# A change to a kernel

A Trainium2 kernel in raw Bass. Each change is traced through the code before it is run; then its result is given, and at the end why.

## The inputs

From the reference program:

~~~python
kernel_name = 'mk_xattn_ffn_d4_seqx_r4_33b433'
~~~

The reference program's inputs, by name, type and shape:

~~~text
x: float32 [2, 1024, 256]
ctx_1024: float32 [2, 77, 256]
mask_BxS2_bk0: bool [2, 77]
mask_BxS2_bf0: bool [2, 77]
mask_BxSxS2_bk0: bool [2, 1024, 77]
L0_xattn_ln_x_w: float32 [256]
L0_xattn_ln_x_b: float32 [256]
L0_xattn_ln_l_w: float32 [256]
L0_xattn_ln_l_b: float32 [256]
L0_xattn_Wq: float32 [256, 512]
L0_xattn_Wkv: float32 [256, 1024]
L0_xattn_q_scale: float32 [64]
L0_xattn_k_scale: float32 [64]
L0_xattn_Wo: float32 [512, 256]
L0_xattn_ln_o_w: float32 [256]
L0_xattn_ln_o_b: float32 [256]
L0_ffn_Wg: float32 [256, 8]
L0_ffn_W1: float32 [8, 256, 512]
L0_ffn_W2: float32 [8, 512, 256]
L1_xattn_Wq: float32 [256, 256]
L1_xattn_bq: float32 [256]
L1_xattn_Wk: float32 [256, 256]
L1_xattn_bk: float32 [256]
L1_xattn_Wv: float32 [256, 256]
L1_xattn_bv: float32 [256]
L1_xattn_Wo: float32 [256, 256]
L1_xattn_bo: float32 [256]
L1_ffn_ln1_g: float32 [256]
L1_ffn_ln1_b: float32 [256]
L1_ffn_w_qkv: float32 [256, 768]
L1_ffn_b_qkv: float32 [768]
L1_ffn_w_o: float32 [256, 256]
L1_ffn_b_o: float32 [256]
L1_ffn_ln2_g: float32 [256]
L1_ffn_ln2_b: float32 [256]
L1_ffn_gate_w: float32 [256, 8]
L1_ffn_gate_b: float32 [8]
L1_ffn_W1: float32 [8, 256, 1024]
L1_ffn_b1: float32 [8, 1024]
L1_ffn_W2: float32 [8, 1024, 256]
L1_ffn_b2: float32 [8, 256]
L2_xattn_Wq: float32 [256, 256]
L2_xattn_Wkv: float32 [512, 256]
L2_xattn_Wo: float32 [256, 256]
L2_xattn_nbias: float32 [1]
L2_ffn_gate_w: float32 [8, 256]
L2_ffn_gate_b: float32 [8]
L2_ffn_w1: float32 [8, 256, 1024]
L2_ffn_b1: float32 [8, 1024]
L2_ffn_w2: float32 [8, 1024, 256]
L2_ffn_b2: float32 [8, 256]
L3_xattn_Wq: float32 [256, 256]
L3_xattn_Wkv: float32 [512, 256]
L3_ffn_w_gate: float32 [704, 256]
L3_ffn_w_up: float32 [704, 256]
L3_ffn_w_down: float32 [256, 704]
~~~

## The kernel

This version passes the check below. Parts that the changes do not touch are left out, as marked.

~~~python
from contextlib import ExitStack
import numpy as np
import concourse.bass as bass
from concourse import mybir
ALU = mybir.AluOpType
ACT = mybir.ActivationFunctionType
AX = mybir.AxisListType
F32 = mybir.dt.float32
F32R = mybir.dt.float32r
BF16 = mybir.dt.bfloat16
I32 = mybir.dt.int32
U32 = mybir.dt.uint32
U8 = mybir.dt.uint8
P = 128
B, S, D = 2, 1024, 256
T = B * S
NT = T // P
BT = S // P
DC = D // P
KV = 77
H16, HD16 = 16, 16
GH = P // HD16
E = 8
LN_EPS = 1e-5
NEG = -1e30
class Stage:
# ... lines 27 to 38 left out
        done = self.stack.__exit__(*exc)
        Stage.retired = Stage.retired + self.semaphores
        return done
    def sb(self, name, shape, dt=F32):
        return self.stack.enter_context(self.nc.sbuf_tensor(f"{self.name}_{name}", shape, dt))
    def ps(self, name, shape, dt=F32):
        return self.stack.enter_context(self.nc.psum_tensor(f"{self.name}_{name}", shape, dt))
    def sem(self, name):
        self.semaphores.append(self.nc.alloc_semaphore(name=f"{self.name}_{name}"))
        return self.semaphores[-1]
    def block(self):
        return self.stack.enter_context(self.nc.Block())
class Core:
    def __init__(self, nc, stage):
        self.nc = nc
        self.x = stage.sb("x", [P, NT, D])
        self.xT = stage.sb("xT", [P, DC, T])
# ... lines 56 to 65 stand in the diff
    return w.rearrange("(c p) n -> p c n", p=P)
def across(w, n):
    return w.rearrange("(o n) -> o n", o=1).to_broadcast([P, n])
def tile_pairs(eng, n, body):
    for u in range(4):
        body(u, u % 2, u < 2)
    with eng.Fori(1, n // 4) as i:
        for u in range(4):
            body(4 * i + u, u % 2, False)
def load_inputs(nc, core, x, ctx):
    with Stage(nc, "load") as st:
        ctx_sb = st.sb("ctx_sb", [KV, B, D])
        turned_ps = st.ps("turned_ps", [P, B, DC, P])
        x_loaded, ctx_loaded = st.sem("x_loaded"), st.sem("ctx_loaded")
        consts, turned, copied = st.sem("consts"), st.sem("turned"), st.sem("copied")
        block = st.block()
        @block.sync
# ... lines 83 to 91 stand in the diff
            pool.memset(core.ident[:], 0.0).then_inc(consts, 1)
            pool.memset(core.head_mask[:], 1.0).then_inc(consts, 1)
            pool.wait_ge(consts, 2)
            pool.affine_select(out=core.ident[:], in_=core.ident[:], compare_op=ALU.not_equal, fill=1.0,
                               base=0, pattern=[[-1, P]], channel_multiplier=1).then_inc(consts, 1)
            pool.affine_select(out=core.head_mask[:], in_=core.head_mask[:], compare_op=ALU.is_ge, fill=0.0,
                               base=0, pattern=[[-HD16, GH]], channel_multiplier=1).then_inc(consts, 1)
# ... lines 99 to 106 stand in the diff
            pe.wait_ge(ctx_loaded, 16)
            for b in range(B):
                for c in range(DC):
                    pe.transpose(turned_ps[:, b, c, 0:KV], ctx_sb[:, b, c * P:(c + 1) * P],
                                 core.ident[0:KV, 0:KV]).then_inc(turned, 1)
# ... lines 112 to 117 left out
def store_output(nc, core, out):
    with Stage(nc, "store") as st:
        stored = st.sem("stored")
        block = st.block()
        @block.sync
        def _(sp):
            sp.dma_start(out.rearrange("b (t p) d -> p (b t) d", p=P), core.x[:]).then_inc(stored, 16)
            sp.wait_ge(stored, 16)
def layer_norm(nc, core, name, rows_out=None, second_eps=None, gain=None, shift=None,
               source=None):
    source = core.x if source is None else source
    with Stage(nc, name) as st:
# ... lines 130 to 138 left out
        affine = st.sb("affine", [P, 2, DC])
# ... lines 140 to 145 left out
        if gain is not None:
            @block.sync
            def _(sp):
                sp.dma_start(affine[:, 0, :], column(gain, DC)).then_inc(loaded, 16)
                sp.dma_start(affine[:, 1, :], column(shift, DC)).then_inc(loaded, 16)
        @block.vector
        def _(dve):
# ... lines 153 to 157 left out
            dve.tensor_tensor(diff[:], stats[:, :, 1], stats[:, :, 4], ALU.subtract).then_inc(moments, 1)
# ... lines 159 to 178 left out
            def body(t, u, first):
                if rows_out is not None:
                    dve.tensor_scalar(rows_out[:, bass.ds(t, 1), :].rearrange("p o d -> p (o d)"),
                                      source[:, bass.ds(t, 1), :].rearrange("p o d -> p (o d)"),
                                      mean[:, bass.ds(t, 1)], rstd[:, bass.ds(t, 1)],
                                      ALU.subtract, ALU.mult).then_inc(rows_done, 1)
                if not first:
                    dve.wait_ge(turned, t - 1)
                dve.tensor_scalar(hat[:, u, :], source[:, bass.ds(t, 1), :].rearrange("p o d -> p (o d)"),
                                  mean[:, bass.ds(t, 1)], factor[:, bass.ds(t, 1)],
                                  ALU.subtract, ALU.mult).then_inc(hat_done, 1)
# ... lines 190 to 194 left out
            def body(t, u, first):
                pe.wait_ge(hat_done, t + 1)
                if not first:
                    pe.wait_ge(copied, t - 1)
                for c in range(DC):
                    done = pe.transpose(hat_ps[:, u, c * P:(c + 1) * P], hat[:, u, c * P:(c + 1) * P],
                                        core.ident[:])
                done.then_inc(turned, 1)
            tile_pairs(pe, NT, body)
        @block.scalar
        def _(act):
# ... lines 206 to 212 left out
            def body(t, u, first):
                act.wait_ge(turned, t + 1)
                if gain is None:
                    act.activation(core.xT[:, :, bass.ds(t * P, P)], hat_ps[:, u, 0:D].rearrange(
                        "p (c n) -> p c n", c=DC), ACT.Copy).then_inc(copied, 1)
                    return
                for c in range(DC):
                    dst = core.xT[:, c, bass.ds(t * P, P)]
                    src = hat_ps[:, u, c * P:(c + 1) * P]
                    done = act.activation(dst, src, ACT.Identity, scale=affine[:, 0, c:c + 1],
                                          bias=affine[:, 1, c:c + 1])
                done.then_inc(copied, 1)
# ... lines 225 to 234 left out
def cross_attention(nc, core, name, wq, wk, wv, transposed, wo=None, bq=None, bk=None, bv=None, bo=None,
# ... lines 236 to 238 left out
    PARTS = B * DC
# ... lines 240 to 246 left out
    with Stage(nc, name) as st:
# ... lines 248 to 302 left out
        def at_least(eng, sem, value):
            if not (isinstance(value, int) and value <= 0):
                eng.wait_ge(sem, value)
# ... lines 306 to 427 left out
            def body(i):
                for r in range(GH):
                    score(i, r)
                    if r == 1 and not is_first(i):
                        value(2 * i - 1, 1)
                    if r == 3 and not is_first(i):
                        turn(2 * i - 1)
                    if r == 5:
                        value(2 * i, 0)
                    if r == 7:
                        turn(2 * i)
# ... lines 439 to 653 left out
        self.top = stage.sb("top", [P, choices, NT])
def gate(nc, core, name, routing, w, transposed, bias, kind, probs_out=None):
# ... lines 656 to 664 left out
        hot, top = routing.hot, routing.top
# ... lines 666 to 676 left out
        wide = [P, NT, E]
        by_quarter = score[:].rearrange("p (q j) e -> p q j e", q=4)
        def chain(eng, sem, at=0):
            count = [at]
            def after(ins):
                ins.then_inc(sem, 1)
                count[0] += 1
                eng.wait_ge(sem, count[0])
# ... lines 685 to 780 left out
        ones = st.sb("ones", [P, P])
# ... lines 782 to 786 left out
        zeros = st.sb("zeros", [E, T])
# ... lines 788 to 790 left out
        back = back_ps[:, 0:NT * E].rearrange("p (t e) -> p t e", e=E)
        count_ps = st.ps("count_ps", [P, 512])
        least_ps = st.ps("least_ps", [E, 512])
        summed, counted = st.sem("summed"), st.sem("counted")
        least_ready, least_turned = st.sem("least_ready"), st.sem("least_turned")
        turned, copied, found = st.sem("turned"), st.sem("copied"), st.sem("found")
# ... lines 797 to 866 left out
    wide = [P, NT, E]
# ... lines 868 to 871 left out
        top = routing.top[:, 0, :]
# ... lines 873 to 882 left out
            def after(ins):
                nonlocal n
                ins.then_inc(step, 1)
                n += 1
                dve.wait_ge(step, n)
# ... lines 888 to 911 left out
def head_attention(nc, core, name, spec, q_dram, k_dram, mask_dram, values, out):
    N, NU, HW, KEYS, QU = spec.n, spec.units, spec.width, spec.keys, spec.q_units
    W1 = HW + 1
    BUFS, LEAD, LAG = 4, 2, 2
# ... lines 916 to 985 left out
        def at_least(eng, sem, value):
            if not (isinstance(value, int) and value <= 0):
                eng.wait_ge(sem, value)
# ... lines 989 to 1043 left out
            def body(n, u, j):
                if not beyond(n, LEAD - 1):
                    load_max(n + LEAD - 1, (u + LEAD - 1) % BUFS)
                if not beyond(n, BUFS - 1) and not beyond(n, -1):
                    sp.wait_ge(value_done, GROUPS * n)
                    load(n + BUFS - 1, (u - 1) % BUFS)
# ... lines 1050 to 1151 left out
            def body(n, u, j):
                for i in range(NU):
                    rows = spec.chunk_rows(i // QU)
                    act.wait_ge(score_done, NU * n + i + 1)
                    at_least(act, value_done, groups_upto(n, i - PROBS))
                    if APART:
                        at_least(act, added, adds_upto(n, i - PROBS))
                    act.activation(probs[0:rows, slot(u, i), :], score_ps[0:rows, i % RING, :], ACT.Exp,
                                   scale=spec.scale).then_inc(exp_done, 1)
                    if i == LAG - 1 + len(VALUE_TIMES) and not beyond(n, -1):
                        copy(n - 1, (u - 1) % 2)
# ... lines 1163 to 1263 left out
def quad_attention(nc, core, name, q_dram, k_dram, values, q_narrow, k_narrow, out):
# ... lines 1265 to 1273 left out
    PEAKS = BT * HALVES * 2
    AHEAD = PEAKS + 8
# ... lines 1276 to 1289 left out
    number, count = {}, 0
# ... lines 1291 to 1466 left out
def output_rows(nc, core, name, spec, heads_out, wo, bo, target, norm=None, whole_rows=None):
# ... lines 1468 to 1479 left out
        rows = st.sb("rows", [P, NT if norm is not None else 1, D])
# ... lines 1481 to 1542 left out
            def after(ins):
                nonlocal n
                ins.then_inc(step, 1)
                n += 1
                dve.wait_ge(step, n)
# ... lines 1548 to 1580 left out
        whole = st.sb("whole", [P, 2, 512])
# ... lines 1582 to 1708 left out
        mask_ready, stored = st.sem("mask_ready"), st.sem("stored")
# ... lines 1710 to 1812 left out
            def after(ins):
                nonlocal n
                ins.then_inc(step, 1)
                n += 1
                dve.wait_ge(step, n)
# ... lines 1818 to 1895 left out
def fp4_weights(nc, core, name, rows_in, w_gate, w_up, w_down, gateT, upT, downT, I):
    TILES = 4
    FULL = I // P
    IC = -(-I // P)
    with Stage(nc, name) as st:
        raw = [st.sb(f"raw{k}", [P, IC, D]) for k in range(2)]
        raw_down = st.sb("raw_down", [P, DC, I])
        small, large, wide = (Fp4Scratch(st, n, w) for n, w in (("small", D), ("large", I), ("wide", FULL * D)))
# ... lines 1904 to 1910 left out
        def _(pool):
            n = 0
            def after(ins):
                nonlocal n
                ins.then_inc(pool_step, 1)
                n += 1
                pool.wait_ge(pool_step, n)
            pool.wait_ge(scaled, 1)
            for t in range(0, NT, TILES):
                part = slice(t * D, (t + TILES) * D)
# ... lines 1921 to 1945 left out
            def after(ins):
                nonlocal n
                ins.then_inc(step, 1)
                n += 1
                dve.wait_ge(step, n)
# ... lines 1951 to 1978 left out
        def _(act):
            n = 0
            for i, (src, rows, j0, blocks, dst) in enumerate(pieces):
# ... lines 1982 to 1988 left out
                act.activation(dst[0:P - tail, blocks - 1, :], turned_ps[0:P - tail, i % 2, blocks - 1, 0:rows],
                               ACT.Copy).then_inc(copied, 1)
            act.wait_ge(copied, len(pieces))
def fp4_ffn(nc, core, name, gateT, upT, downT, I):
    IC = -(-I // P)
    HI = I // 2
    with Stage(nc, name) as st:
# ... lines 1996 to 1998 left out
        hT = st.sb("hT", [P, IC, P])
# ... lines 2000 to 2002 left out
        up_ps = st.ps("up_ps", [P, 2, 512])
        h_ps = st.ps("h_ps", [P, 2, 512 // P, P])
        down_ps = st.ps("down_ps", [P, 512])
# ... lines 2006 to 2008 left out
        down_done, added = st.sem("down_done"), st.sem("added")
# ... lines 2010 to 2018 left out
        def at_least(eng, sem, value):
            if not (isinstance(value, int) and value <= 0):
                eng.wait_ge(sem, value)
# ... lines 2022 to 2024 left out
        def _(sp):
            def place(t, u, i):
                at_least(sp, gate_done, t - 1)
                sp.dma_start(xqT[:, u, :, :], core.xT[:, :, bass.ds(t * P, P)]).then_inc(x_placed[u], 16)
            tiles(sp, place)
        TILE_STEPS = 8
# ... lines 2031 to 2037 left out
        def _(dve):
            def body(t, u, i):
                base = t * TILE_STEPS
# ... lines 2041 to 2046 left out
                def after(ins):
                    nonlocal count
                    ins.then_inc(step, 1)
                    count += 1
                    dve.wait_ge(step, base + count)
# ... lines 2052 to 2060 left out
            def add(t):
                row = core.x[:, bass.ds(t, 1), :].rearrange("p o d -> p (o d)")
                dve.wait_ge(down_done, t + 1)
                dve.tensor_tensor(row, row, down_ps[:, 0:D], ALU.add).then_inc(added, 1)
# ... lines 2065 to 2068 left out
        def _(pe):
            def finish(t, u):
# ... lines 2071 to 2082 left out
                done.then_inc(down_done, 1)
            def body(t, u, i):
                pe.wait_ge(x_placed[u], 16 * (i + 1))
                at_least(pe, h_done, t)
                for w, bank in ((gateT, gate_ps), (upT, up_ps)):
                    for a in range(2):
                        for c in range(DC):
                            done = pe.matmul(bank[:, a, 0:HI], xqT[:, u, c, :], w[:, c, a * HI:(a + 1) * HI],
                                             start=(c == 0), stop=(c == DC - 1))
                done.then_inc(gate_done, 1)
                if not (isinstance(t, int) and t == 0):
                    finish(t - 1, 1 - u)
# ... lines 2095 to 2097 left out
        def _(act):
            def copy_h(t):
                act.wait_ge(h_turned, t + 1)
                at_least(act, down_done, t)
                act.activation(hT[:, 0:4, :], h_ps[:, 0, :, :], ACT.Copy)
                if IC > 5:
                    act.activation(hT[:, 4:IC - 1, :], h_ps[:, 1, 0:IC - 5, :], ACT.Copy)
                last = I - (IC - 1) * P
                act.activation(hT[0:last, IC - 1, :], h_ps[0:last, 1, IC - 5, :], ACT.Copy).then_inc(h_copied, 1)
            def body(t, u, i):
                act.wait_ge(gate_done, t + 1)
                act.activation(silu[:, u, :].rearrange("p (a n) -> p a n", a=2), gate_ps[:, :, 0:HI],
                               ACT.Silu).then_inc(silu_done, 1)
                if not (isinstance(t, int) and t == 0):
# ... lines 2112 to 2166 stand in the diff
            b1_all = st.sb("b1_all", [P, E, FC])
            b1_now = st.sb("b1_now", [P, WB, FC])
            b2_now = st.sb("b2_now", [P, WB, D])
            b1_dram = nc.dram_tensor(f"{name}_b1", [E, P, FC], F32, kind="Internal").ap()
            b1_turned, b1_copied, b1_out = st.sem("b1_turned"), st.sem("b1_copied"), st.sem("b1_out")
        block = st.block()
        def at_least(eng, sem, value):
# ... lines 2174 to 2193 stand in the diff
            if has_bias:
                sp.dma_start(b1_raw[:], b1).then_inc(b1_out, 16)
# ... lines 2196 to 2202 stand in the diff
                at_least(sp, act_done, FC * (s - WB + 1))
                sp.dma_start(w1_sb[:, u, :, :], w1[bass.ds(e, 1), :, :].rearrange(
                    "o (c p) f -> p (o c) f", p=P)).then_inc(w1_loaded[u], 16)
# ... lines 2206 to 2222 stand in the diff
            pool.wait_ge(consts, 1)
            pool.affine_select(out=lower[:], in_=ones[:], compare_op=ALU.is_ge, fill=0.0, base=-1,
# ... lines 2225 to 2251 stand in the diff
                pe.wait_ge(b1_out, 16)
                for f in range(FC):
# ... lines 2254 to 2274 stand in the diff
                pe.wait_ge(row_copied, s + 1)
                for f in range(FC):
                    at_least(pe, act_done, s * FC + f - 3)
                    for c in range(DC):
                        done = pe.matmul(up_ps[:, f % 4, 0:SLOT], w1_sb[:, u, c, f * P:(f + 1) * P],
                                         rowT[:, u % 2, c, :], start=(c == 0), stop=(c == DC - 1))
                    done.then_inc(up_done, 1)
# ... lines 2282 to 2293 stand in the diff
                    turn(s + 1, (u + 1) % WB, i + (u + 1) // WB)
                up(s, u, i)
# ... lines 2296 to 2302 stand in the diff
                act.wait_ge(b1_turned, 1)
                act.activation(b1_all[:], up_ps[:, 1, 0:FC * E].rearrange("p (f e) -> p e f", e=E),
                               ACT.Copy).then_inc(b1_copied, 1)
            if affine is not None:
                act.wait_ge(const_loaded, 32)
            def copy_rows(s, u):
# ... lines 2309 to 2318 stand in the diff
            def body(s, u, i):
                if not is_last(s):
# ... lines 2321 to 2327 stand in the diff
                    act.activation(hT[:, u % 2, f, :], up_ps[:, f % 4, 0:SLOT], func, bias=bias).then_inc(act_done, 1)
            slots(act, body)
        @block.vector
        def _(dve):
            n = 0
            def after(ins):
                nonlocal n
                ins.then_inc(step, 1)
                n += 1
                dve.wait_ge(step, n)
            if K == 2:
                dve.tensor_tensor(member[:], routing.hot[:, 0, :, :], routing.hot[:, 1, :, :],
# ... lines 2340 to 2407 stand in the diff
    with Stage(nc, "core") as top, nc.allow_non_contiguous_dma(reason="vectors of one number a partition"):
        core = Core(nc, top)
        load_inputs(nc, core, a["x"], a["ctx_1024"])
        if "L0_xattn" in stages:
            layer_norm(nc, core, "ln0x", second_eps=LN_EPS, gain=a["L0_xattn_ln_l_w"], shift=a["L0_xattn_ln_l_b"])
            spec = HeadSpec(8, 64, S + KV, 8.0, F32, 65, 65, False, 2)
            with Stage(nc, "self0") as att:
                values = att.sb("values", [P, spec.n, spec.chunks, spec.width + 1])
                heads_out = att.sb("heads_out", [P, spec.n, BT, spec.width])
                q_dram = nc.dram_tensor("l0_queries", [1, spec.n, spec.width, S], F32, kind="Internal").ap()
# ... lines 2418 to 2425 left out
        if "L0_ffn" in stages:
            with Stage(nc, "moe0") as moe:
                rows = moe.sb("rows", [P, NT, D])
                layer_norm(nc, core, "ln0f", rows_out=rows)
                routing = Routing(moe, 1)
                probs = moe.sb("probs", [P, NT, E])
                chosen = moe.sb("chosen", [P, NT, E])
# ... lines 2433 to 2439 stand in the diff
            cross_attention(nc, core, "x1", a["L1_xattn_Wq"], a["L1_xattn_Wk"], a["L1_xattn_Wv"], False,
                            wo=a["L1_xattn_Wo"], bq=a["L1_xattn_bq"], bk=a["L1_xattn_bk"], bv=a["L1_xattn_bv"],
                            bo=a["L1_xattn_bo"], key_mask=a["mask_BxS2_bf0"])
        if "L1_ffn" in stages:
            with Stage(nc, "l1f") as keep:
                rows = keep.sb("rows", [P, NT, D])
                layer_norm(nc, core, "ln1f", rows_out=rows, second_eps=LN_EPS, gain=a["L1_ffn_ln1_g"],
                           shift=a["L1_ffn_ln1_b"])
# ... lines 2448 to 2460 left out
                hats = keep.sb("hats", [P, NT, D])
                layer_norm(nc, core, "ln1g", rows_out=hats, gain=a["L1_ffn_ln2_g"], shift=a["L1_ffn_ln2_b"], source=rows)
                add_rows(nc, core, "add1", rows)
# ... lines 2464 to 2470 stand in the diff
            layer_norm(nc, core, "ln2x")
            wkv = a["L2_xattn_Wkv"]
            cross_attention(nc, core, "x2", a["L2_xattn_Wq"], wkv[0:D, :], wkv[D:2 * D, :], True,
                            wo=a["L2_xattn_Wo"], pair_mask=a["mask_BxSxS2_bk0"], nbias=a["L2_xattn_nbias"])
        if "L2_ffn" in stages:
            with Stage(nc, "moe2") as moe:
                rows = moe.sb("rows", [P, NT, D])
# ... lines 2478 to 2484 stand in the diff
            wkv = a["L3_xattn_Wkv"]
            cross_attention(nc, core, "x3", a["L3_xattn_Wq"], wkv[0:D, :], wkv[D:2 * D, :], True)
        if "L3_ffn" in stages:
            I = a["L3_ffn_w_gate"].shape[0]
            IC = -(-I // P)
            with Stage(nc, "ffn3") as ffn:
                rows = ffn.sb("rows", [P, NT, D])
# ... lines 2492 to 2498 left out
def kernel(**inputs):
# ... lines 2500 to 2503 left out
    for name, value in inputs.items():
        value = np.ascontiguousarray(value)
        arrays[f"in_{name}"] = value
        args[name] = nc.dram_tensor(f"in_{name}", value.shape, mybir.dt.from_np(value.dtype),
                                    kind="ExternalInput").ap()
# ... lines 2509 to 2512 left out
~~~

## The check

Each version is built for the chip and then run in the instruction-level simulator with its race detector on. The run must end, and the outputs must be finite and agree with the reference within bounds. A version can fail by a data race, a semaphore race, a deadlock, NaN or inf, wrong values, a read of memory that it has not written, or a refusal by the build. The simulator fills memory that was never written with NaN and refuses most reads of bytes that still belong to an earlier tile. The race detector takes semaphore waits and drains, with what follows from them, as order. Queue order serves between TensorE's matmuls and transposes, except in the row-tile case below; on another engine it does not order a compute instruction's write after an earlier compute instruction's read, whatever the distance. It also counts as data races, when nothing orders them, two engines on one PSUM bank and 32-partition quadrant, reads included; two matmuls from different row tiles of one tiling mode into one bank and quadrant; and two Pool instructions in which different Q7 cores both read or both write the same 16 partitions, the cores being counted from each operand's start partition. A wait on an engine's compute instruction covers its earlier compute instructions. Most reads of SBUF or PSUM bytes last written under another tensor's name are refused, padding included.

## Change 1, to the kernel above

~~~diff
--- before.py
+++ after.py
@@ -56,10 +56,8 @@
         self.ident = stage.sb("ident", [P, P])
         self.ctxT = stage.sb("ctxT", [P, DC, B, KV])
         self.head_mask = stage.sb("head_mask", [P, GH])
-        self.zeros = stage.sb("zeros", [P, D])
-        self.slots_cleared = stage.sem("slots_cleared")
-        self.row_slots, self.out_slots = (nc.dram_tensor(x, [SLOTS_MOST * SLOT, D], F32, kind="Internal").ap()
-                                          for x in ("row_slots", "out_slots"))
+        self.rows_dram = nc.dram_tensor("rows_dram", [T, D], F32, kind="Internal").ap()
+        self.y_dram = nc.dram_tensor("y_dram", [2 * T + P, D], F32, kind="Internal").ap()
 def column(w, chunks):
     return w.rearrange("(c p) -> p c", c=chunks)
 def chunked(w):
@@ -83,9 +81,6 @@
         def _(sp):
             sp.dma_start(ctx_sb[:], ctx.rearrange("b k d -> k b d")).then_inc(ctx_loaded, 16)
             sp.dma_start(core.x[:], x.rearrange("b (t p) d -> p (b t) d", p=P)).then_inc(x_loaded, 16)
-            sp.wait_ge(consts, 6)
-            sp.dma_start(core.row_slots.rearrange("(a p) d -> p a d", p=P),
-                         core.zeros[:].unsqueeze(1).to_broadcast([P, SLOTS_MOST * SUBS, D])).then_inc(core.slots_cleared, 16)
             sp.wait_ge(x_loaded, 16)
         @block.gpsimd
         def _(pool):
@@ -99,8 +94,7 @@
             pool.wait_ge(consts, 4)
             pool.affine_select(out=core.head_mask[:], in_=core.head_mask[:], compare_op=ALU.is_ge, fill=0.0,
                                base=HD16 - 1, pattern=[[HD16, GH]], channel_multiplier=-1).then_inc(consts, 1)
-            pool.memset(core.zeros[:], 0.0).then_inc(consts, 1)
-            pool.wait_ge(consts, 6)
+            pool.wait_ge(consts, 5)
         @block.tensor
         def _(pe):
             pe.wait_ge(consts, 4)
@@ -2112,55 +2106,68 @@
                     copy_h(t - 1)
             tiles(act, body)
             copy_h(NT - 1)
-SLOT = 256
-SUBS = SLOT // P
-SLOTS_MOST = 2 * T // SLOT + E
-def sparse_experts(nc, core, name, routing, rows, row_slots, out_slots, F, w1, w2, b1, b2, func, affine=None):
+SLOT = P
+def sparse_experts(nc, core, name, routing, rows, F, w1, w2, b1, b2, func, affine=None):
     K = routing.choices
-    SLOTS = K * T // SLOT + E
-    row_slots, out_slots = row_slots[0:SLOTS * SLOT, :], out_slots[0:SLOTS * SLOT, :]
+    KT = K * NT
+    SLOTS = (K * T + E * (SLOT - 1)) // SLOT
     FC = F // P
     WB = 4
-    BACK = 4
+    AHEAD = 3
+    TILES = 4
     has_bias = b1 is not None
-    N_LOADS = 4 if has_bias else 2
+    rows_dram, y_dram = core.rows_dram, core.y_dram
     with Stage(nc, name) as st:
         lower = st.sb("lower", [P, P])
         ones = st.sb("ones", [P, P])
         member = st.sb("member", [P, NT, E])
-        total = [st.sb(f"total{x}", [P, NT, E]) for x in range(2)]
+        total = st.sb("total", [P, E, NT])
+        upto = st.sb("upto", [P, E, NT])
+        carry = st.sb("carry", [P, E, NT])
         place = st.sb("place", [P, NT, E])
         work = st.sb("work", [P, NT, E])
         filled_int = st.sb("filled_int", [P, E], I32)
         slots_of = st.sb("slots_of", [P, E])
-        ends = [st.sb(f"ends{x}", [P, E]) for x in range(2)]
+        ends = st.sb("ends", [P, E])
         first_place = st.sb("first_place", [P, E])
         position = st.sb("position", [P, K, NT])
-        position_int = st.sb("position_int", [P, K, NT], U32)
+        position_int = st.sb("position_int", [P, 3, K, NT], I32)
+        in_slot = st.sb("in_slot", [P, 2, KT])
+        number = st.sb("number", [P, KT, 1])
+        lane = st.sb("lane", [P, P])
+        trash = st.sb("trash", [P, 1])
+        slot_lane = st.sb("slot_lane", [P, SLOTS])
+        hot_place = st.sb("hot_place", [P, KT, P])
+        hot_slot = st.sb("hot_slot", [P, KT, SLOTS])
+        found = st.sb("found", [P, SLOTS])
+        empty = st.sb("empty", [P, SLOTS])
+        goal = st.sb("goal", [P, 2, SLOTS])
+        index = st.sb("index", [P, 2, SLOTS], U32)
         slot_number = st.sb("slot_number", [1, SLOTS, E])
         slot_expert = st.sb("slot_expert", [1, SLOTS])
         expert_int = st.sb("expert_int", [1, SLOTS], I32)
         columns = st.sb("columns", [P, 2, DC])
         w1_sb = st.sb("w1", [P, WB, DC, F])
         w2_sb = st.sb("w2", [P, WB, FC, D])
-        row_sb = st.sb("row", [P, WB, SUBS, D])
+        row_sb = st.sb("row", [P, WB, D])
         rowT = st.sb("rowT", [P, 2, DC, SLOT])
         hT = st.sb("hT", [P, 2, FC, SLOT])
-        y_sb = st.sb("y", [P, 2, SUBS, D])
-        back = st.sb("back", [P, BACK, D])
-        rowT_ps = st.ps("rowT_ps", [P, 2, DC, SLOT])
+        y_sb = st.sb("y", [P, 2, D])
+        back = st.sb("back", [P, 2, K, TILES, D])
+        rowT_ps = st.ps("rowT_ps", [P, 2, 512])
         up_ps = st.ps("up_ps", [P, 4, 512])
-        down_ps = st.ps("down_ps", [P, SUBS, 512])
+        down_ps = st.ps("down_ps", [P, 2, 512])
         consts, step, member_done = st.sem("consts"), st.sem("step"), st.sem("member_done")
-        ranked, placed, scattered = st.sem("ranked"), st.sem("placed"), st.sem("scattered")
-        const_loaded = st.sem("const_loaded")
+        ranked, placed, inverted, indexed = st.sem("ranked"), st.sem("placed"), st.sem("inverted"), st.sem("indexed")
+        hot_done = st.sem("hot_done")
+        const_loaded, rows_out = st.sem("const_loaded"), st.sem("rows_out")
         w1_loaded = [st.sem(f"w1_loaded{u}") for u in range(WB)]
         w2_loaded = [st.sem(f"w2_loaded{u}") for u in range(WB)]
-        row_loaded = [st.sem(f"row_loaded{u}") for u in range(WB)]
+        gathered = [st.sem(f"gathered{u}") for u in range(WB)]
         row_turned, row_copied = st.sem("row_turned"), st.sem("row_copied")
         up_done, act_done, down_done, y_done = st.sem("up_done"), st.sem("act_done"), st.sem("down_done"), st.sem("y_done")
-        stored = [st.sem("stored_even"), st.sem("stored_odd")]
-        gathered = [st.sem(f"gathered{r}") for r in range(BACK)]
+        scattered = [st.sem("scattered_even"), st.sem("scattered_odd")]
+        returned = [st.sem("returned_even"), st.sem("returned_odd")]
         combined = st.sem("combined")
         if has_bias:
             b1_raw = st.sb("b1_raw", [E, F])
@@ -2174,20 +2181,22 @@
             if not (isinstance(value, int) and value <= 0):
                 eng.wait_ge(sem, value)
         def slots(eng, body):
-            last = SLOTS // WB - 1
+            rounds = SLOTS // WB
             for u in range(WB):
                 body(u, u, 0)
-            with eng.Fori(1, last) as i:
+            with eng.Fori(1, rounds) as i:
                 for u in range(WB):
                     body(WB * i + u, u, i)
-            for u in range(WB):
-                body(WB * last + u, u, last)
+            for u in range(SLOTS % WB):
+                body(WB * rounds + u, u, rounds)
         def is_last(s):
             return isinstance(s, int) and s == SLOTS - 1
         def is_first(s):
             return isinstance(s, int) and s == 0
+        LW = 32 if has_bias else 16
         @block.sync
         def _(sp):
+            sp.dma_start(rows_dram.rearrange("(t p) d -> p t d", p=P), rows[:]).then_inc(rows_out, 16)
             if affine is not None:
                 for x in range(2):
                     sp.dma_start(columns[:, x, :], column(affine[x], DC)).then_inc(const_loaded, 16)
@@ -2196,7 +2205,7 @@
                 sp.wait_ge(b1_copied, 1)
                 sp.dma_start(b1_dram.rearrange("e p f -> p e f"), b1_all[:]).then_inc(b1_out, 16)
                 sp.wait_ge(b1_out, 32)
-            sp.wait_ge(placed, 2)
+            sp.wait_ge(placed, 1)
             def body(s, u, i):
                 e = nc.values_load(expert_int[0:1, bass.ds(s, 1)], engines=[mybir.EngineType.SP],
                                    min_val=0, max_val=E - 1)
@@ -2206,17 +2215,21 @@
                 if has_bias:
                     sp.dma_start(b1_now[:, u, :], b1_dram[bass.ds(e, 1), :, :].rearrange(
                         "o p f -> p (o f)")).then_inc(w1_loaded[u], 16)
-                if isinstance(s, int) and s == 0:
-                    sp.wait_ge(scattered, 16 * K * NT)
-                sp.dma_start(row_sb[:, u, :, :], row_slots[bass.ds(s * SLOT, SLOT), :].rearrange(
-                    "(a p) d -> p a d", p=P)).then_inc(row_loaded[u], 16)
-                at_least(sp, y_done, SUBS * (s - WB + 1))
+                at_least(sp, y_done, s - WB + 1)
                 sp.dma_start(w2_sb[:, u, :, :], w2[bass.ds(e, 1), :, :].rearrange(
                     "o (c p) d -> p (o c) d", p=P)).then_inc(w2_loaded[u], 16)
                 if has_bias:
                     sp.dma_start(b2_now[:, u, :], b2[bass.ds(e, 1), :].to_broadcast([P, D])).then_inc(w2_loaded[u], 16)
             slots(sp, body)
-        LW = 32 if has_bias else 16
+            sp.wait_ge(scattered[0], 16 * ((SLOTS + 1) // 2))
+            sp.wait_ge(scattered[1], 16 * (SLOTS // 2))
+            for x in range(NT // TILES):
+                if x >= 2:
+                    sp.wait_ge(combined, TILES * K * (x - 1))
+                for k in range(K):
+                    first = k * T + x * TILES * P
+                    sp.dma_start(back[:, x % 2, k, :, :], y_dram[first:first + TILES * P, :].rearrange(
+                        "(t p) d -> p t d", p=P)).then_inc(returned[x % 2], 16)
         @block.gpsimd
         def _(pool):
             pool.memset(ones[:], 1.0).then_inc(consts, 1)
@@ -2225,27 +2238,32 @@
                                pattern=[[1, P]], channel_multiplier=-1).then_inc(consts, 1)
             pool.iota(slot_number[:], pattern=[[1, SLOTS], [0, E]], base=0, channel_multiplier=0,
                       allow_small_or_imprecise_dtypes=True).then_inc(consts, 1)
-            pool.wait_ge(placed, 1)
-            pool.wait_ge(core.slots_cleared, 16)
-            for t in range(NT):
-                for k in range(K):
-                    pool.indirect_dma_start(row_slots, bass.IndirectOffsetOnAxis(position_int[:, k, t:t + 1], 0),
-                                            rows[:, t, :], None).then_inc(scattered, 16)
-            def store(s, u, i):
-                pool.wait_ge(y_done, SUBS * (s + 1))
-                pool.dma_start(out_slots[bass.ds(s * SLOT, SLOT), :].rearrange("(a p) d -> p a d", p=P),
-                               y_sb[:, u % 2, :, :]).then_inc(stored[u % 2], 16)
-            slots(pool, store)
-            for u in range(2):
-                pool.wait_ge(stored[u], 16 * SLOTS // 2)
-            for t in range(NT):
-                for k in range(K):
-                    j = t * K + k
-                    if j >= BACK:
-                        pool.wait_ge(combined, j - BACK + 1)
-                    pool.indirect_dma_start(back[:, j % BACK, :], None, out_slots,
-                                            bass.IndirectOffsetOnAxis(position_int[:, k, t:t + 1], 0)
-                                            ).then_inc(gathered[j % BACK], 16)
+            pool.iota(lane[:], pattern=[[1, P]], base=0, channel_multiplier=0,
+                      allow_small_or_imprecise_dtypes=True).then_inc(consts, 1)
+            pool.iota(slot_lane[:], pattern=[[1, SLOTS]], base=0, channel_multiplier=0,
+                      allow_small_or_imprecise_dtypes=True).then_inc(consts, 1)
+            pool.iota(number[:], pattern=[[P, KT], [0, 1]], base=1, channel_multiplier=1,
+                      allow_small_or_imprecise_dtypes=True).then_inc(consts, 1)
+            pool.iota(trash[:], pattern=[[0, 1]], base=2 * T + 1, channel_multiplier=1,
+                      allow_small_or_imprecise_dtypes=True).then_inc(consts, 1)
+            def gather(s):
+                if s >= WB:
+                    pool.wait_ge(row_turned, s - WB + 1)
+                pool.indirect_dma_start(row_sb[:, s % WB, :], None, rows_dram,
+                                        bass.IndirectOffsetOnAxis(index[:, 0, s:s + 1], 0)
+                                        ).then_inc(gathered[s % WB], 16)
+            def scatter(s):
+                pool.wait_ge(y_done, s + 1)
+                pool.indirect_dma_start(y_dram, bass.IndirectOffsetOnAxis(index[:, 1, s:s + 1], 0),
+                                        y_sb[:, s % 2, :], None).then_inc(scattered[s % 2], 16)
+            pool.wait_ge(indexed, 1)
+            pool.wait_ge(rows_out, 16)
+            for s in range(AHEAD):
+                gather(s)
+            for s in range(SLOTS):
+                if s + AHEAD < SLOTS:
+                    gather(s + AHEAD)
+                scatter(s)
         @block.tensor
         def _(pe):
             if has_bias:
@@ -2254,21 +2272,26 @@
                     done = pe.transpose(up_ps[:, 1, f * E:(f + 1) * E], b1_raw[:, f * P:(f + 1) * P],
                                         core.ident[0:E, 0:E])
                 done.then_inc(b1_turned, 1)
-            pe.wait_ge(consts, 3)
+            pe.wait_ge(consts, 2)
             pe.wait_ge(member_done, 1)
             flat = member[:].rearrange("p t e -> p (t e)")
+            pe.matmul(up_ps[:, 2, 0:NT * E], ones[:], flat, start=True, stop=True).then_inc(ranked, 1)
             pe.matmul(up_ps[:, 0, 0:NT * E], lower[:], flat, start=True, stop=True).then_inc(ranked, 1)
-            pe.matmul(up_ps[:, 2, 0:NT * E], ones[:], flat, start=True, stop=True).then_inc(ranked, 1)
-            pe.wait_ge(placed, 1)
+            for n in range(KT):
+                if n % NT == 0:
+                    pe.wait_ge(hot_done, n // NT + 1)
+                done = pe.matmul(up_ps[:, 3, 0:SLOTS], hot_place[:, n, :], hot_slot[:, n, :], start=(n == 0),
+                                 stop=(n == KT - 1))
+            done.then_inc(inverted, 1)
+            pe.wait_ge(indexed, 1)
             if has_bias:
                 pe.wait_ge(b1_copied, 1)
             def turn(s, u, i):
-                pe.wait_ge(row_loaded[u], 16 * (i + 1))
+                pe.wait_ge(gathered[u], 16 * (i + 1))
                 at_least(pe, row_copied, s - 1)
                 for c in range(DC):
-                    for a in range(SUBS):
-                        done = pe.transpose(rowT_ps[:, u % 2, c, a * P:(a + 1) * P],
-                                            row_sb[:, u, a, c * P:(c + 1) * P], core.ident[:])
+                    done = pe.transpose(rowT_ps[:, u % 2, c * P:(c + 1) * P], row_sb[:, u, c * P:(c + 1) * P],
+                                        core.ident[:])
                 done.then_inc(row_turned, 1)
             def up(s, u, i):
                 pe.wait_ge(w1_loaded[u], LW * (i + 1))
@@ -2282,12 +2305,11 @@
             def down(s, u, i):
                 pe.wait_ge(w2_loaded[u], LW * (i + 1))
                 pe.wait_ge(act_done, (s + 1) * FC)
-                for a in range(SUBS):
-                    at_least(pe, y_done, (s - 1) * SUBS + a + 1)
-                    for f in range(FC):
-                        done = pe.matmul(down_ps[:, a, 0:D], hT[:, u % 2, f, a * P:(a + 1) * P], w2_sb[:, u, f, :],
-                                         start=(f == 0), stop=(f == FC - 1))
-                    done.then_inc(down_done, 1)
+                at_least(pe, y_done, s - 1)
+                for f in range(FC):
+                    done = pe.matmul(down_ps[:, u % 2, 0:D], hT[:, u % 2, f, :], w2_sb[:, u, f, :],
+                                     start=(f == 0), stop=(f == FC - 1))
+                done.then_inc(down_done, 1)
             turn(0, 0, 0)
             def body(s, u, i):
                 if not is_last(s):
@@ -2296,7 +2318,7 @@
                 if not is_first(s):
                     down(s - 1, (u - 1) % WB, i - (u == 0))
             slots(pe, body)
-            down(SLOTS - 1, WB - 1, SLOTS // WB - 1)
+            down(SLOTS - 1, (SLOTS - 1) % WB, (SLOTS - 1) // WB)
         @block.scalar
         def _(act):
             if has_bias:
@@ -2309,10 +2331,11 @@
                 act.wait_ge(row_turned, s + 1)
                 at_least(act, up_done, FC * (s - 1))
                 if affine is None:
-                    act.activation(rowT[:, u % 2, :, :], rowT_ps[:, u % 2, :, :], ACT.Copy).then_inc(row_copied, 1)
+                    act.activation(rowT[:, u % 2, :, :], rowT_ps[:, u % 2, 0:D].rearrange("p (c n) -> p c n", c=DC),
+                                   ACT.Copy).then_inc(row_copied, 1)
                     return
                 for c in range(DC):
-                    done = act.activation(rowT[:, u % 2, c, :], rowT_ps[:, u % 2, c, :], ACT.Identity,
+                    done = act.activation(rowT[:, u % 2, c, :], rowT_ps[:, u % 2, c * P:(c + 1) * P], ACT.Identity,
                                           scale=columns[:, 0, c:c + 1], bias=columns[:, 1, c:c + 1])
                 done.then_inc(row_copied, 1)
             copy_rows(0, 0)
@@ -2321,7 +2344,7 @@
                     copy_rows(s + 1, u + 1)
                 if has_bias:
                     act.wait_ge(w1_loaded[u], LW * (i + 1))
-                at_least(act, down_done, SUBS * (s - 1))
+                at_least(act, down_done, s - 1)
                 for f in range(FC):
                     act.wait_ge(up_done, s * FC + f + 1)
                     bias = b1_now[:, u, f:f + 1] if has_bias else 0.0
@@ -2340,68 +2363,84 @@
                                   ALU.add).then_inc(member_done, 1)
             else:
                 dve.tensor_copy(member[:], routing.hot[:, 0, :, :]).then_inc(member_done, 1)
-            dve.wait_ge(ranked, 2)
+            after(dve.memset(carry[:], 1.0))
+            after(dve.memset(carry[:, :, 0:1], 0.0))
+            dve.wait_ge(ranked, 1)
             wide = [P, NT, E]
             tile_total = up_ps[:, 2, 0:NT * E].rearrange("p (t e) -> p t e", e=E)
-            after(dve.tensor_copy(total[0][:], tile_total))
-            a, shift = 0, 1
-            while shift < NT:
-                x, y = total[a], total[1 - a]
-                after(dve.tensor_copy(y[:, 0:shift, :], x[:, 0:shift, :]))
-                after(dve.tensor_tensor(y[:, shift:NT, :], x[:, shift:NT, :], x[:, 0:NT - shift, :], ALU.add))
-                a, shift = 1 - a, 2 * shift
-            upto = total[a]
-            after(dve.tensor_scalar(first_place[:], upto[:, NT - 1, :], float(SLOT - 1), None, ALU.add))
-            after(dve.tensor_copy(filled_int[:], first_place[:]))
+            after(dve.tensor_copy(total[:], tile_total.rearrange("p t e -> p e t")))
+            after(dve.tensor_tensor_scan(upto[:].rearrange("p e t -> p (e t)"), carry[:].rearrange("p e t -> p (e t)"),
+                                         total[:].rearrange("p e t -> p (e t)"), 0.0, ALU.mult, ALU.add))
+            after(dve.tensor_scalar(filled_int[:], upto[:, :, NT - 1], float(SLOT - 1), None, ALU.add))
             after(dve.tensor_scalar(filled_int[:], filled_int[:], SLOT.bit_length() - 1, None,
                                     ALU.logical_shift_right))
             after(dve.tensor_copy(slots_of[:], filled_int[:]))
-            after(dve.tensor_copy(ends[0][:], slots_of[:]))
-            b, shift = 0, 1
-            while shift < E:
-                x, y = ends[b], ends[1 - b]
-                after(dve.tensor_copy(y[:, 0:shift], x[:, 0:shift]))
-                after(dve.tensor_tensor(y[:, shift:E], x[:, shift:E], x[:, 0:E - shift], ALU.add))
-                b, shift = 1 - b, 2 * shift
-            after(dve.tensor_tensor(first_place[:], ends[b][:], slots_of[:], ALU.subtract))
+            after(dve.tensor_tensor_scan(ends[:], carry[:, :, 1], slots_of[:], 0.0, ALU.mult, ALU.add))
+            after(dve.tensor_tensor(first_place[:], ends[:], slots_of[:], ALU.subtract))
             after(dve.tensor_scalar(first_place[:], first_place[:], float(SLOT), None, ALU.mult))
-            after(dve.tensor_tensor(place[:], upto[:], tile_total, ALU.subtract))
-            after(dve.tensor_tensor(place[:], place[:], up_ps[:, 0, 0:NT * E].rearrange("p (t e) -> p t e", e=E),
-                                    ALU.add))
-            after(dve.tensor_tensor(place[:], place[:], first_place[:].unsqueeze(1).to_broadcast(wide), ALU.add))
+            after(dve.tensor_tensor(upto[:], upto[:], total[:], ALU.subtract))
+            after(dve.tensor_tensor(upto[:], upto[:], first_place[:].unsqueeze(2).to_broadcast([P, E, NT]), ALU.add))
+            dve.wait_ge(ranked, 2)
+            after(dve.tensor_tensor(place[:], upto[:].rearrange("p e t -> p t e"),
+                                    up_ps[:, 0, 0:NT * E].rearrange("p (t e) -> p t e", e=E), ALU.add))
             for k in range(K):
                 after(dve.tensor_tensor(work[:], place[:], routing.hot[:, k, :, :], ALU.mult))
                 after(dve.tensor_reduce(position[:, k, :], work[:], AX.X, ALU.add))
-            dve.tensor_copy(position_int[:], position[:]).then_inc(placed, 1)
-            dve.wait_ge(consts, 3)
+            after(dve.tensor_copy(position_int[:, 0, :, :], position[:]))
+            after(dve.tensor_scalar(position_int[:, 1, :, :], position_int[:, 0, :, :], SLOT - 1, None,
+                                    ALU.bitwise_and))
+            after(dve.tensor_scalar(position_int[:, 2, :, :], position_int[:, 0, :, :], SLOT.bit_length() - 1, None,
+                                    ALU.logical_shift_right))
+            after(dve.tensor_copy(in_slot[:], position_int[:, 1:3, :, :].rearrange("p x k t -> p x (k t)")))
+            dve.wait_ge(consts, 7)
+            for k in range(K):
+                part = slice(k * NT, (k + 1) * NT)
+                after(dve.tensor_tensor(hot_slot[:, part, :], slot_lane[:].unsqueeze(1).to_broadcast([P, NT, SLOTS]),
+                                        in_slot[:, 1, part].unsqueeze(2).to_broadcast([P, NT, SLOTS]), ALU.is_equal))
+                after(dve.tensor_tensor(hot_slot[:, part, :], hot_slot[:, part, :],
+                                        number[:, part, :].to_broadcast([P, NT, SLOTS]), ALU.mult))
+                dve.tensor_tensor(hot_place[:, part, :], lane[:].unsqueeze(1).to_broadcast([P, NT, P]),
+                                  in_slot[:, 0, part].unsqueeze(2).to_broadcast([P, NT, P]),
+                                  ALU.is_equal).then_inc(hot_done, 1)
             after(dve.tensor_tensor(slot_number[:], slot_number[:],
-                                    ends[b][0:1, :].unsqueeze(1).to_broadcast([1, SLOTS, E]), ALU.is_ge))
+                                    ends[0:1, :].unsqueeze(1).to_broadcast([1, SLOTS, E]), ALU.is_ge))
             after(dve.tensor_reduce(slot_expert[:], slot_number[:], AX.X, ALU.add))
             after(dve.tensor_scalar(slot_expert[:], slot_expert[:], float(E - 1), None, ALU.min))
             dve.tensor_copy(expert_int[:], slot_expert[:]).then_inc(placed, 1)
+            dve.wait_ge(inverted, 1)
+            after(dve.tensor_copy(found[:], up_ps[:, 3, 0:SLOTS]))
+            after(dve.tensor_scalar(empty[:], found[:], 0.0, None, ALU.is_equal))
+            after(dve.scalar_tensor_tensor(out=goal[:, 1, :], in0=empty[:], scalar=trash[:, 0:1], in1=found[:],
+                                           op0=ALU.mult, op1=ALU.add))
+            after(dve.tensor_scalar(goal[:, 1, :], goal[:, 1, :], 1.0, None, ALU.subtract))
+            after(dve.tensor_scalar(empty[:], found[:], float(T), float(T), ALU.is_gt, ALU.mult))
+            after(dve.tensor_tensor(goal[:, 0, :], found[:], empty[:], ALU.subtract))
+            after(dve.tensor_scalar(goal[:, 0, :], goal[:, 0, :], 1.0, 0.0, ALU.subtract, ALU.max))
+            dve.tensor_copy(index[:], goal[:]).then_inc(indexed, 1)
             def body(s, u, i):
                 if has_bias:
                     dve.wait_ge(w2_loaded[u], LW * (i + 1))
                 if not (isinstance(s, int) and s < 2):
-                    dve.wait_ge(stored[u % 2], 16 * (2 * i + u // 2))
-                for a in range(SUBS):
-                    dve.wait_ge(down_done, s * SUBS + a + 1)
-                    if has_bias:
-                        done = dve.tensor_tensor(y_sb[:, u % 2, a, :], down_ps[:, a, 0:D], b2_now[:, u, :], ALU.add)
-                    else:
-                        done = dve.tensor_copy(y_sb[:, u % 2, a, :], down_ps[:, a, 0:D])
-                    done.then_inc(y_done, 1)
+                    dve.wait_ge(scattered[u % 2], 16 * (2 * i + u // 2))
+                dve.wait_ge(down_done, s + 1)
+                if has_bias:
+                    dve.tensor_tensor(y_sb[:, u % 2, :], down_ps[:, u % 2, 0:D], b2_now[:, u, :],
+                                      ALU.add).then_inc(y_done, 1)
+                else:
+                    dve.tensor_copy(y_sb[:, u % 2, :], down_ps[:, u % 2, 0:D]).then_inc(y_done, 1)
             slots(dve, body)
-            for t in range(NT):
+            j = 0
+            for x in range(NT // TILES):
+                dve.wait_ge(returned[x % 2], 16 * K * (x // 2 + 1))
                 for k in range(K):
-                    j = t * K + k
-                    dve.wait_ge(gathered[j % BACK], 16 * (j // BACK + 1))
                     if k:
-                        dve.wait_ge(combined, j)
-                    dve.scalar_tensor_tensor(out=core.x[:, t, :], in0=back[:, j % BACK, :],
-                                             scalar=routing.top[:, k, t:t + 1], in1=core.x[:, t, :],
-                                             op0=ALU.mult, op1=ALU.add).then_inc(combined, 1)
-            dve.wait_ge(combined, K * NT)
+                        dve.wait_ge(combined, TILES * (K * x + k))
+                    for y in range(TILES):
+                        t = x * TILES + y
+                        dve.scalar_tensor_tensor(out=core.x[:, t, :], in0=back[:, x % 2, k, y, :],
+                                                 scalar=routing.top[:, k, t:t + 1], in1=core.x[:, t, :],
+                                                 op0=ALU.mult, op1=ALU.add).then_inc(combined, 1)
+            dve.wait_ge(combined, KT)
 STAGES = ("L0_xattn", "L0_ffn", "L1_xattn", "L1_ffn", "L2_xattn", "L2_ffn", "L3_xattn", "L3_ffn")
 def build(nc, a, out, stages=STAGES):
     Stage.retired = []
@@ -2433,7 +2472,7 @@
                 gate(nc, core, "gate0", routing, a["L0_ffn_Wg"], False, None, "expert_choice", probs)
                 choose_for_experts(nc, core, "choice0", probs, chosen)
                 pick_expert(nc, "pick0", probs, chosen, routing)
-                sparse_experts(nc, core, "experts0", routing, rows, core.row_slots, core.out_slots, 2 * D,
+                sparse_experts(nc, core, "experts0", routing, rows, 2 * D,
                                a["L0_ffn_W1"], a["L0_ffn_W2"], None, None, ACT.Gelu)
         if "L1_xattn" in stages:
             layer_norm(nc, core, "ln1x")
@@ -2464,7 +2503,7 @@
                 with Stage(nc, "moe1") as moe:
                     routing = Routing(moe, 2)
                     gate(nc, core, "gate1", routing, a["L1_ffn_gate_w"], False, a["L1_ffn_gate_b"], "pair_softmax")
-                    sparse_experts(nc, core, "experts1", routing, hats, core.row_slots, core.out_slots, 4 * D,
+                    sparse_experts(nc, core, "experts1", routing, hats, 4 * D,
                                    a["L1_ffn_W1"], a["L1_ffn_W2"], a["L1_ffn_b1"], a["L1_ffn_b2"], ACT.Relu,
                                    affine=(a["L1_ffn_ln2_g"], a["L1_ffn_ln2_b"]))
         if "L2_xattn" in stages:
@@ -2478,7 +2517,7 @@
                 layer_norm(nc, core, "ln2f", rows_out=rows)
                 routing = Routing(moe, 2)
                 gate(nc, core, "gate2", routing, a["L2_ffn_gate_w"], True, a["L2_ffn_gate_b"], "pair_probs")
-                sparse_experts(nc, core, "experts2", routing, rows, core.row_slots, core.out_slots, 4 * D,
+                sparse_experts(nc, core, "experts2", routing, rows, 4 * D,
                                a["L2_ffn_w1"], a["L2_ffn_w2"], a["L2_ffn_b1"], a["L2_ffn_b2"], ACT.Relu)
         if "L3_xattn" in stages:
             layer_norm(nc, core, "ln3x")
~~~

### Trace

1. Hunks in order.
- `Core`: `zeros`, `slots_cleared`, `row_slots`, `out_slots` go; `rows_dram` [2048, 256] and `y_dram` [4224, 256] come.
- `load_inputs`: the zero fill goes; the last `consts` wait becomes 5.
- `sparse_experts` head: SLOT = 128, new SLOTS, new index tensors, `rowT_ps` and `down_ps` [P, 2, 512], new semaphores.
- `slots`: remainder trips; `LW` moves up.
- SP: writes `rows_dram`, waits `placed` 1, loads `back` from `y_dram`.
- Pool: four more iotas, indirect `gather` and `scatter`.
- PE: rank matmuls swapped, a group into `up_ps[:, 3]`, new `turn` and `down`.
- ACT: new views, `down_done` count.
- DVE: scans, one-hot tensors, `index`, new `y_sb` and combine loops.
- Three call sites lose two arguments.

2. Counts. NT = 16. K = 1: SLOTS = (2048 + 1016) // 128 = 23, rounds 5, remainder 3. K = 2: (4096 + 1016) // 128 = 39, rounds 9, remainder 3. Slots needed are at most floor((K·T + 8·127)/128), the same numbers. `is_last` sees the int 22 or 38 in the remainder. The final `down(22, 2, 5)` waits `w2_loaded[2]` at LW·6; buffer 2 gets slots 2, 6, …, 22, six loads.

3. `consts` in `load_inputs`: two memsets and three selects give 5. In `sparse_experts`: `ones` 1, `lower` 2, `slot_number` 3, four iotas 7. PE needs `ones` and `lower` and waits 2; DVE waits 7 before reading `lane`, `slot_lane`, `number`, `slot_number`, and `trash` later. The iotas write distinct tensors.

4. SBUF at K = 2, F = 1024, per partition: `w1` and `w2` 32 KiB each, `hot_place` 16, `back` 16, `hT` 8, `hot_slot` 4.9, `b1_raw` 4, `b2_now` 4, `row` 4, `rowT` 2, `y` 2, small tensors about 6, `Core` 34, `rows` and `hats` 32: about 197 KiB, plus any tensors that lines 2448 to 2460, which are left out, may keep open. The old stage held `hT` 16, `row` 8, `rowT` 4, `y` 4, `back` 4, so growth is about 17 KiB. The visible total stays some 10 KiB under 208. PSUM: 2 + 4 + 2 = 8 banks.

5. Are the early PSUM banks ordered? Bank 2 of `up_ps` is read by DVE after `ranked` 1 while PE writes bank 0, another bank. Bank 0 is read after `ranked` 2. Bank 3 is written after `hot_done`, read after `inverted`. ACT reads bank 1 after `b1_turned`. `up` overwrites these only behind `pe.wait_ge(indexed, 1)` and `b1_copied`, and `indexed` is the last DVE instruction of the prologue.

6. DVE neighbours. `member` is written without `after`, but no later DVE instruction touches it. The two `carry` memsets each have `after`. The `hot_place` write has no self-wait; for k = 1 the next instruction writes the other half of `hot_slot` and both only read `in_slot`. PE's wait on `hot_done` k + 1 covers the earlier `hot_slot` writes. `expert_int` goes only to SP through `placed`, now incremented once, matching the wait of 1.

7. Is the inversion right? `number[p, n]` = 128n + p + 1, so for n = 16k + t it is k·2048 + token + 1. The matmul gives `found[lane, slot]` = sum over tokens of `hot_place`·`hot_slot`, one term per occupied position, at most 4096, in fp32. Empty: `goal[1]` = 4097 + p − 1, rows 4096 to 4223, inside `y_dram` and unique within one scatter. `goal[0]`: found 2049 gives 0, found 2048 gives 2047, empty gives max(−1, 0) = 0, a written row. Empty lanes therefore carry finite data, replacing the zero fill. The scan with `carry` 0 at t = 0 restarts per expert; `carry[:, :, 1]` is all ones, so `ends` is a running sum. Each (k, token) has one position if `routing.hot` is one-hot; those lines are left out.

8. Operands. `tensor_scalar(filled_int, upto…, add)` writes whole numbers to int32. `bitwise_and` is int32 to int32, like the existing shift. The scans have all inputs in SBUF from partition 0. The `place` add takes one PSUM input. The Trainium skill does not say what shapes `iota` with `[0, 1]` patterns accepts; the counts match the tensors.

9. Gather chain. Pool waits `indexed` and `rows_out` 16. gather(4) waits `row_turned` 1, so turn(0) has read `row_sb[:, 0]`. One gather per buffer is in flight, so `gathered[u]` steps cleanly. Deadlock? Pool order: g0, g1, g2, g3, scatter 0, g4, scatter 1. PE order: turn 0, turn 1, up 0, turn 2, up 1, down 0, turn 3, up 2, down 1, turn 4. scatter(0) needs down 0, which needs g2 only; turn 4 needs g4, issued after scatter(0). In general turn(s+1) needs scatter(s−3), hence down(s−3), already passed. No cycle forms.

10. `down_ps` and `y_sb`. down(s) waits `y_done` s − 1, the read of slot s − 2 in the same bank. DVE at slot s waits `scattered[u % 2]` at 16·(2i + u//2): s = 2 gives 16, s = 5 gives 32 (scatters 1 and 3), s = 22 gives 176 (scatters 0 to 20). `rowT_ps` waits `row_copied` s − 1, and `hT` waits `down_done` s − 1; both fit two buffers. `w2_sb` and `b2_now` reloads wait `y_done` s − 3.

11. Are writes to `y_dram` ordered? scatter(s) waits only `y_done` s + 1. The DVE instruction behind that increment waited on `scattered[s % 2]` for scatter(s − 2), not scatter(s − 1). Does another path reach scatter(s − 1)? Its completion is awaited first by DVE at slot s + 1, which comes after `y_done` s + 1. PE, ACT and Pool never wait on `scattered`. So scatter(s − 1) and scatter(s) are unordered. The Trainium skill, "DMA: Bandwidth & Descriptors", states that two DMAs through one queue are ordered only by a wait on the completion semaphore.

12. Do they write the same bytes? Every empty lane p goes to row 4096 + p, whatever the slot. Neighbouring slots collide when both have lane p empty. Experts use at most SLOTS slots, reached only when nearly every expert leaves a remainder of 1. At K = 1, typical counts give about 16 + 4 = 20 used slots of 23, so slots 20, 21, 22 are wholly empty. Scatters 21 and 22 both write rows 4096 to 4223. Even one empty trailing slot collides with the partial slot before it. This is a write-after-write on DRAM with no order, in `experts0`. The old `store` wrote disjoint slices per slot.

13. Return path. SP waits `scattered[0]` 16·12 and `scattered[1]` 16·11 at SLOTS = 23, the full counts. `back[:, x % 2]` at x = 2 waits `combined` 4K, the end of group 0. DVE waits `returned` 16·K·(x//2 + 1), the full count; k = 1 waits `combined` 4·(2x + 1) before rereading `core.x`. The total is KT. Rows read, 0 to K·T − 1, are each written by one scatter.

14. Weighing. Counts, banks and values close, and no deadlock appears. The one fault is steps 11 and 12: adjacent scatters share the trash rows with no semaphore between them, on every schedule, for almost any routing. The trash rows are never read, so outputs would be right; a pass needs the detector to overlook indirect writes. A build refusal of a new operand or of space would come earlier, but no printed line shows one. The forecast is a data race on `y_dram`.

Verdict before the run: it fails with a data race (chance of passing: 17 in 100).

### Result

The version failed with a data race.

~~~text
RaceCondition: Single-core race (core 0)
WRITE(y_dram) without proper synchronization with prior op WRITE(y_dram) that updates experts0_scattered_even to 160, but this WRITE only waited on experts0_scattered_even >= 144 since its last clear or decrement (21 increments before that are not counted). Both are SDMA packets (numbered per (queue, engine) ring, over the whole run, in the order their producers registered them): prior is packet #40 on SWDGE queue 0 (qPoolDynamic) engine 15; current is packet #42 on SWDGE queue 0 (qPoolDynamic) engine 15: same ring (engine 15), but no packet from #40 up to (not including) #42 carries DMB or WB [cut]
Prior Instruction I-6856 :  PL DMACopy out=[dt.float32@y_dram_set:[[256, 4224], [1, 256]]] in=[dt.float32@experts0_y_set:[[512, 128], [1, 256]], dt.uint32@experts0_index_set+41:[[46, 128], [1, 1]], R[Pool_last_index_6854]] queue=qPoolDynamic mode=Copy oob_is_err=True cce_op=AluOpType.bypass single_packet=False ant_dge_precooked=False  update:S[experts0_scattered_even]+=16
Current Instruction I-6864 :  PL DMACopy out=[dt.float32@y_dram_set:[[256, 4224], [1, 256]]] in=[dt.float32@experts0_y_set+256:[[512, 128], [1, 256]], dt.uint32@experts0_index_set+42:[[46, 128], [1, 1]], R[Pool_last_index_6862]] queue=qPoolDynamic mode=Copy oob_is_err=True cce_op=AluOpType.bypass single_packet=False ant_dge_precooked=False  update:S[experts0_scattered_odd]+=16
~~~

## Trying a fix

Steps 11 and 12 found this. Index columns 41 and 42, less 23, name scatters 18 and 19; their empty lanes share trash rows of `y_dram`. Count 160 belongs to scatter 18, but scatter 19 is ordered only behind `experts0_scattered_even` 144, which is scatter 16. The message's end is cut.

~~~diff
--- before.py
+++ after.py
@@ -2255,4 +2255,6 @@
             def scatter(s):
                 pool.wait_ge(y_done, s + 1)
+                if s >= 1:
+                    pool.wait_ge(scattered[(s - 1) % 2], 16 * ((s + 1) // 2))
                 pool.indirect_dma_start(y_dram, bass.IndirectOffsetOnAxis(index[:, 1, s:s + 1], 0),
                                         y_sb[:, s % 2, :], None).then_inc(scattered[s % 2], 16)
~~~

Scatter s now waits for the full count of scatter s - 1: 16 for s = 1, 160 for s = 19. The next increment of that parity is scatter s + 1, issued after the wait, so no semaphore race appears. No cycle forms, since scatter s - 1 is already issued and needs no later Pool work. All three expert stages share the line. The remaining risk is a fault in `experts1` or `experts2`, with K = 2 and biases, or in values, hidden by the early stop. Chance of passing: 87 in 100.

The patched version passed the check.

The run confirms that the full count of scatter s − 1 closes the race; it was not run on a chip. "ordered only behind" is too strong: DVE's slot 19 also waits for scatter 17, by `scattered_odd` 144. The patch cures the fault, but every adjacent pair loses its overlap, rows shared or not, and later gathers queue behind the wait. Separate trash rows per slot, in `trash` and `y_dram`, are another place to mend.

## Why change 1 failed

The Trainium skill, "DMA: Bandwidth & Descriptors", gives the rule: one queue or engine does not order two DMA writes, and the order to rely on is a wait on the first one's full completion count. The original `store` wrote disjoint slices of `out_slots`, so it needed no such wait.

The code reads back only rows below K·T, so no output depends on which trash write lands last; the checker objects to the missing order all the same.

The trace in hindsight. The forecast was right. Steps 11 and 12 decided it with the real cause and named no second fault.

Step 12 has one false clause: SLOTS is "reached only when nearly every expert leaves a remainder of 1". At K = 1, 23 slots need 23·128 − 2048 = 896 empty lanes, so eight nonzero remainders summing to 128; 16 each suffices.

Step 12's pair, scatters 21 and 22, was a guess at the routing; the message reports an earlier pair. Steps 4 and 7 rested on left-out lines. Step 4's "small tensors about 6" is also too low: the small tensors printed for the stage sum to about 8.5 KiB at K = 2, so its visible total is about 199 KiB and the margin under 208 about 9. Its growth of 17 KiB leaves the small tensors out; with them, and less `zeros`, it is about 19.

The build accepted the space and the operands doubted in steps 4, 8 and 14, and the detector does follow indirect writes. The patched version also ran the two K = 2 expert stages, which the first run never reached.

To carry over. When an indirect scatter sends unused lanes to a dump area, check that the dump indices differ between all scatters that can be in flight together, not only within one, or that a completion wait orders those scatters. With even and odd completion semaphores guarding two source buffers, scatter s is ordered after s − 2 but not after s − 1.
